# A change to a kernel

A Trainium2 kernel in raw Bass. Each change is traced through the code before it is run; then its result is given, and at the end why.

## The inputs

From the reference program:

~~~python
kernel_name = 'mk_sandwich_d1_jaxref_r8_130b8c'
~~~

The reference program's inputs, by name, type and shape:

~~~text
L0_attn_x: float32 [16, 512, 128]
L0_attn_Wq: float32 [128, 128]
L0_attn_bq: float32 [128]
L0_attn_Wk: float32 [128, 128]
L0_attn_bk: float32 [128]
L0_attn_Wv: float32 [128, 128]
L0_attn_bv: float32 [128]
L0_attn_Wp: float32 [128, 128]
L0_attn_bp: float32 [128]
L0_ffn_gate_w: float32 [128, 16]
L0_ffn_gate_b: float32 [16]
L0_ffn_w1: float32 [16, 128, 176]
L0_ffn_b1: float32 [16, 176]
L0_ffn_w3: float32 [16, 128, 176]
L0_ffn_b3: float32 [16, 176]
L0_ffn_w2: float32 [16, 176, 128]
L0_ffn_b2: float32 [16, 128]
L0_ffn_sw1: float32 [128, 352]
L0_ffn_sb1: float32 [352]
L0_ffn_sw3: float32 [128, 352]
L0_ffn_sb3: float32 [352]
L0_ffn_sw2: float32 [352, 128]
L0_ffn_sb2: float32 [128]
~~~

## The kernel

This version passes the check below. Parts that the changes do not touch are left out, as marked.

~~~python
from contextlib import ExitStack
import numpy as np
import concourse.bass as bass
from concourse import mybir
F32 = mybir.dt.float32
BF16 = mybir.dt.bfloat16
U32 = mybir.dt.uint32
I32 = mybir.dt.int32
ALU = mybir.AluOpType
ACT = mybir.ActivationFunctionType
AX = mybir.AxisListType
P = 128
NT = 4
NH, HS = 16, 8
HG = 4
NG = NH // HG
NPART = 3
# ... lines 18 to 27 left out
def free_ap(ap, dims, offset=0):
    return bass.AP(ap.tensor, ap.offset + offset, [list(ap.ap[0])] + [list(d) for d in dims])
class Steps:
    def __init__(self, sem, per):
        self.sem, self.per, self.k, self.base = sem, per, 0, 0
# ... lines 33 to 41 left out
def wait(eng, sem, value):
    if isinstance(value, int) and value <= 0:
        return
    eng.wait_ge(sem, value)
# ... lines 46 to 49 left out
P2_N = len(P2_UNITS)
FOLDED = 3 * NPART
LN_STEPS = 2 * NT
C_STEPS = LN_STEPS + 1
# ... lines 54 to 66 stand in the diff
    "third0@1 third1@1 stats@2 sin0@2 sin1@2 sin2@2 T@1 sin3@2 R@2 rstd@3 normal@3 third0@2 second@1 X@2 V Q@2 "
    "cos@2 third1@2 stats@3 sin0 T@2 X sin1 sin2 Q sin3 p0 R rstd p1 normal p2 p3 p4 cos p5 p6 second@2 p7 p8 p9 "
    "p10 p11 stats p12 T sin0@4 sin1@4 p13 p14 X@4 M0 p15 N0 second O0 Q@4 p16 sin2@4 p17 cos@4 third0 third1 sin3@4 "
# ... lines 70 to 79 stand in the diff
              rX=-1, rL=-1, choose=-1, rexp=-1, chosen=-1, K=-2, place=-2, U=-2, G=-2, H=-2, D=-2, d=-2)
FIRST, LAST = -1, 0
GROUPED = ("s", "v", "mask", "heads")
WIDE_STEPS = ("V", "X", "Q", "Y", "W", "T", "p", "rX", "rL", "U")
MISC_STEPS = ("heads", "M", "K")
SCORE_STEPS = dict(s=1, D=1)
class Step:
    def __init__(self, what, offset, group, n):
        self.what, self.offset, self.group, self.n = what, offset, group, n
def schedule(text):
    steps = []
    for word in text.split():
        name, _, moved = word.partition("@")
        what = name.rstrip("0123456789.")
        at = [int(d) for d in name[len(what):].split(".") if d]
        group = at.pop(0) if what in GROUPED else 0
        steps.append(Step(what, int(moved) if moved else OFFSET[what], group, at[0] if at else 0))
    return steps
class Ring:
    def __init__(self, B, uses, buffers):
        self.users, self.at, self.buffers = [], {}, buffers
# ... lines 101 to 108 left out
    def buffer(self, b, step, part=0):
        return self.at[self.key(b, step, part)] % self.buffers
    def before(self, b, step, part=0):
        n = self.at[self.key(b, step, part)] - self.buffers
        return self.users[n] if n >= 0 else None
FRONT, STEPS, REST = schedule(START), schedule(ORDER), schedule(DRAIN)
GATE = next(s for s in STEPS if s.what == "rL")
UPS = [s for s in STEPS if s.what == "U"]
def program(nc, x, Wq, bq, Wk, bk, Wv, bv, Wp, bp, gate_w, gate_b, w1, b1, w3, b3, w2, b2,
            sw1, sb1, sw3, sb3, sw2, sb2, cos, sin, out):
    B, T, C = x.shape
    E, _, INTER = w1.shape
    HALF = INTER // 2
    CH = [(c, min(P, sw1.shape[1] - c)) for c in range(0, sw1.shape[1], P)]
    NCH = len(CH)
# ... lines 124 to 126 left out
    NK = NT * TOPK
    SPARE = NBLK - TS
    WIDE_RING = Ring(B, lambda step: int(step.what in WIDE_STEPS), 2)
# ... lines 130 to 134 left out
    with ctx:
        def sb(name, shape, dt=F32):
            return ctx.enter_context(nc.sbuf_tensor(name, shape, dt))
        def sem(name):
            return ctx.enter_context(nc.semaphore(name))
# ... lines 140 to 144 left out
        wide = [ctx.enter_context(nc.psum_tensor(f"wide{n}", [P, 2, 512], F32)) for n in range(2)]
# ... lines 146 to 159 left out
        bp_rows = sb("bp_rows", [P, P], BF16)
# ... lines 161 to 173 left out
        rstd = sb("rstd", [P, NT])
# ... lines 175 to 269 left out
        row = lambda a: a.rearrange("(o n) -> o n", o=1)
        def iterations(eng, body):
# ... lines 272 to 275 left out
        def wide_free(eng, b, step):
            read_by = dict(V=v_ready, X=xnT_ready, Q=qk_biased, Y=yT_ready, W=z_biased, T=rest_ready,
                           rX=r_xT_ready, rL=r_biased)
            last = WIDE_RING.before(b, step)
            if last is None:
                return
            user, c, _ = last
# ... lines 283 to 289 stand in the diff
        def score_free(eng, b, step, part=0):
            last = SCORE_RING.before(b, step, part)
            if last is None:
                return
            user, c, _ = last
            if user.what == "s":
                eng.wait_ge(exp_done, (c * NG + user.group) * P2_N + user.n + 1)
            else:
                eng.wait_ge(s_out_ready, c + 1)
        def misc_free(eng, b, step):
# ... lines 300 to 302 left out
            user, c, _ = last
            if user.what == "heads":
                eng.wait_ge(y_ready, c * NG + user.group + 1)
            elif user.what == "M":
                eng.wait_ge(m_ready[user.n], c + 1)
            else:
                eng.wait_ge(k_masked, c + 1)
        def apart(eng):
            eng.sem_inc(waits_passed, 1)
# ... lines 312 to 320 left out
        sw2_sb = sb("sw2_sb", [P, NCH, P])
        sb3_half = sb("sb3_half", [P, NCH])
        sb3_col = sb("sb3_col", [P, NCH])
# ... lines 324 to 330 left out
        before = sb("before", [P, P], BF16)
        upto = sb("upto", [E, NPART, E], BF16)
        prior = sb("prior", [E, NPART, E], BF16)
        onesb = sb("onesb", [P, P], BF16)
# ... lines 335 to 341 stand in the diff
        lg = sb("lg", [P, NT, E])
        lmax = sb("lmax", [P, NT])
        ex = sb("ex", [P, NT, E])
        esum = sb("esum", [P, NT])
# ... lines 346 to 348 left out
        chosen = [sb(f"chosen{n}", [P, NK + 1, E], BF16) for n in range(2)]
        zr = [sb(f"zr{n}", [P, NT, ROW]) for n in range(2)]
        hT = sb("hT", [P, T])
# ... lines 352 to 366 left out
        s_aT = [sb(f"s_aT{c}", [P, T])[0:m] for c, (_, m) in enumerate(CH)]
        s_h = [sb(f"s_h{n}", [P, T]) for n in range(2)]
        s_th = [sb(f"s_th{n}", [P, T]) for n in range(2)]
        s_g = [sb(f"s_g{n}", [P, T]) for n in range(2)]
# ... lines 371 to 379 left out
        e_th = [view(s_th[n], F32, [INTER]) for n in range(2)]
        e_s = [view(s_h[n], F32, [INTER]) for n in range(2)]
        e_a = [view(s_th[n], F32, [INTER], INTER) for n in range(2)]
# ... lines 383 to 388 left out
        c_mv = [sb(f"c_mv{n}", [P, NT, 2]) for n in range(2)]
        f_rstd = sb("f_rstd", [P, NT])
        f_mv = sb("f_mv", [P, NT, 2])
        f_st = sb("f_st", [P, NT, 6])
# ... lines 393 to 399 stand in the diff
        r_rstd = sem("r_rstd")
        r_normalised = sem("r_normalised")
        r_transposed = sem("r_transposed")
# ... lines 403 to 427 left out
        rows_cleared = sem("rows_cleared")
        p_done = sem("p_done")
        bias_kept = sem("bias_kept")
# ... lines 431 to 433 left out
        s_gate_biased = sem("s_gate_biased")
# ... lines 435 to 438 left out
        e_matched = sem("e_matched")
        weights_ready = sem("weights_ready")
        ids_ready = sem("ids_ready")
# ... lines 442 to 448 stand in the diff
        e_transposed = sem("e_transposed")
        e_xT_ready = sem("e_xT_ready")
        e_up = sem("e_up")
# ... lines 452 to 463 left out
        c_varied = sem("c_varied")
        c_rooted = sem("c_rooted")
        c_shift = sem("c_shift")
# ... lines 467 to 473 stand in the diff
        assert GROUPS % ROUND == 0 and B == 2 * (ROUNDS - 1) and (E + 1) * CAP < 1 << 24 and B * T <= CAP - P
        token_v = token_d[0:TS * P, :].rearrange("(b p t k) c -> b p (t k c)", b=B, t=NT, p=P)
        def both(eng, sems, rounds, unit):
            for s in sems:
                eng.wait_ge(s, rounds // 2 * unit)
        def rounds(eng, body):
# ... lines 480 to 483 left out
        def _(sp):
# ... lines 485 to 487 left out
            for n, v in enumerate((bq, bk)):
                sp.dma_start(bqkv_bc[:, n * P:(n + 1) * P], row(v).to_broadcast([P, P])).then_inc(weights_in, 16)
            sp.dma_start(bv_col[:], bv.rearrange("(h o) -> h o", o=1)).then_inc(weights_in, 16)
            sp.dma_start(bp_bc[:], row(bp).to_broadcast([P, P])).then_inc(weights_in, 16)
            sp.dma_start(cos_sb[:], cos).then_inc(weights_in, 16)
# ... lines 493 to 498 left out
            def shuffle(b, e, half):
                hs_ = slice(half * NH // 2, (half + 1) * NH // 2)
                at = half * NH // 2 * T
                for a in range(NPART):
                    rows = slice(a * NPART * HS, (a + 1) * NPART * HS)
# ... lines 504 to 511 left out
            def body(i):
# ... lines 513 to 517 left out
                if exists(i, -1):
                    wait(sp, x1_ready, i - 1)
                    apart(sp)
                    sp.dma_start(xr[:], x_v[i - 1]).then_inc(xr_in, 16)
                if i > -4 and exists(i, 4):
                    wait(sp, xn_ready, i + 4)
# ... lines 524 to 527 left out
                if i == B - 2:
# ... lines 529 to 531 left out
                    sp.dma_start(w2_sb[HALF:HALF + 1, :, 1, :], b2.rearrange("(o e) d -> o e d", o=1)).then_inc(w2_in, 16)
                if i == B - 1:
                    sp.wait_ge(p2_scores, (B - 1) * P2_N * NG)
                    sp.dma_start(w13_sb[:, :, 0:INTER], w1.rearrange("e d h -> d e h")).then_inc(w13_in, 16)
# ... lines 536 to 575 left out
            def block_in(r, j):
# ... lines 577 to 582 left out
                _, rows = nc.values_load_multi_w_load_instructions(
# ... lines 584 to 618 left out
        def _(pool):
# ... lines 620 to 642 left out
            for matrix, compare in ((upto, ALU.is_ge), (prior, ALU.is_gt)):
                nc.gpsimd.affine_select(out=matrix[:], in_=matrix[:], compare_op=compare, fill=0.0, base=0,
                                        pattern=[[0, NPART], [1, E]], channel_multiplier=-1).then_inc(ident_ready, 1)
            def inverse_deviation(out_, var, added, before, done, sums=vareps):
                apart(pool)
                nc.gpsimd.tensor_scalar(sums[:, 0:out_.shape[1]], var, EPS, None, ALU.add).then_inc(added, 1)
# ... lines 649 to 651 left out
            def normalised(src, mv_, rstd_, dst, centred, done, b):
                nc.gpsimd.tensor_tensor(dst, src[:], free_ap(mv_[:, 0, :], [[2, NT], [0, P]]), ALU.subtract).then_inc(centred, 1)
                pool.wait_ge(centred, b + 1)
                nc.gpsimd.tensor_tensor(dst, dst, free_ap(rstd_[:], [[1, NT], [0, P]]), ALU.mult).then_inc(done, 1)
            def body(i):
                for step in (FRONT if i < 0 else STEPS if i < B else REST):
# ... lines 658 to 663 left out
                    elif step.what == "zrstd":
# ... lines 665 to 667 left out
                    elif step.what == "normal":
                        wait(pool, x_transposed, b)
                        pool.wait_ge(x_rstd, b + 1)
                        normalised(xt, mv, rstd, xn[:], x_centred, xn_ready, b)
                    elif step.what == "Z":
                        pool.wait_ge(z_rstd, b + 1)
                        normalised(z, mv2, rstd2, z[:], z_centred, z_ready, b)
                    elif step.what == "rnormal":
                        e = b % 2
                        wait(pool, d_out[e], until(b, e, 16 * NK))
                        apart(pool)
                        nc.gpsimd.iota(zr[e][:, :, P:P + 1].rearrange("p t c -> p (t c)"), pattern=[[TOPK, NT]],
                                       base=b * NT * TOPK * P, channel_multiplier=NT * TOPK,
# ... lines 681 to 694 stand in the diff
                            pool.wait_ge(places_ready, b + 1)
                            pool.wait_ge(row_ready, b + 1)
                            pool.wait_ge(row_numbered, b + 1)
                            pool.wait_ge(r_normalised, b + 1)
# ... lines 699 to 702 left out
                    elif step.what == "rrstd":
# ... lines 704 to 712 left out
                    elif step.what == "sin":
                        if n == 0:
# ... lines 715 to 717 left out
                            wait(pool, rotated, 2 * b)
                        nc.gpsimd.tensor_tensor(
# ... lines 720 to 722 left out
                            ALU.mult).then_inc(rope_sin, 1)
                    elif step.what == "R":
                        pool.wait_ge(rope_cos, b + 1)
                        pool.wait_ge(rope_sin, NT * (b + 1))
                        wait(pool, qk_transposed, b)
                        heads_first = [[P, NT], [HS, NH], [1, HS]]
                        for half in range(2):
                            nc.gpsimd.tensor_tensor(free_ap(rot[:, half * NT // 2, 0, :], [[P, NT], [1, NH], [NH, HS]]),
                                                    free_ap(ra[:, half * NT // 2, :], heads_first),
                                                    free_ap(rb[:, half * NT // 2, :], heads_first), ALU.add).then_inc(rotated, 1)
                    elif step.what == "residual":
                        pool.wait_ge(z_ready, b + 1)
                        pool.wait_ge(xr_in, 16 * (b + 1))
                        nc.gpsimd.tensor_tensor(z[:], z[:], xr[:], ALU.add).then_inc(x1_ready, 1)
# ... lines 737 to 758 left out
            def finish(b):
                pool.wait_ge(c_normal, NT * (b + 1))
                nc.gpsimd.tensor_tensor(z_all[:, b, :, :], z_all[:, b, :, :], x1_all[:, b, :, :], ALU.add).then_inc(c_ready, 1)
# ... lines 762 to 765 left out
                    finish(b - 1)
            finish(B - 1)
        @block.scalar
        def _(act):
# ... lines 770 to 780 stand in the diff
                         (gw_sb[:], gate_w), (gb_bc[:], row(gate_b).to_broadcast([P, E]))):
# ... lines 782 to 792 stand in the diff
                    b, g, n = i + step.offset, step.group, step.n
                    e = b % 2
                    if step.what in WIDE_STEPS:
                        unit = wide[WIDE_RING.buffer(b, step)]
                    if step.what == "splits":
                        act.wait_ge(bias_split, 1)
                        act.wait_ge(rows_cleared, 5)
# ... lines 800 to 806 stand in the diff
                        N = T - kb * P
                        act.wait_ge(p2_scores, b * P2_N * NG + u + 1)
                        wait(act, pv_done, (b * NG + g - 1) * NT + kb + 1)
                        nc.scalar.activation(free_ap(prob[kb][:, hs_[0], :], [[1, N * len(hs_)]]),
                                             score[SCORE_RING.buffer(b, step)][:, 0:N * len(hs_)],
                                             ACT.Exp, scale=SCALE).then_inc(exp_done, 1)
                    elif step.what == "v" and n == NT - 1:
                        act.wait_ge(pv_done, (b * NG + g + 1) * NT)
                        wait(act, heads_transposed, b * NG + g)
                        nc.scalar.activation(oT[:], heads_ps[:], ACT.Copy).then_inc(heads_copied, 1)
                    elif step.what == "M":
                        act.wait_ge(max_transposed[n], b + 1)
                        wait(act, m_in[n], 16 * NPART * b)
                        nc.scalar.activation(mparts[n][:, 0, :], misc[0:NH // 2 * NT, 0:P], ACT.Copy, scale=-1.0).then_inc(m_first[n], 1)
# ... lines 821 to 823 left out
                    elif step.what == "Y":
                        act.wait_ge(y_transposed, b + 1)
                        wait(act, projected, b)
                        nc.scalar.activation(yT[:], unit[:, 0, :], ACT.Copy).then_inc(yT_ready, 1)
                    elif step.what == "rX":
                        act.wait_ge(r_transposed, b + 1)
                        wait(act, s_gate_up, NCH * b)
                        wait(act, r_logits, b)
                        nc.scalar.activation(hT[:], unit[:, 0, :], ACT.Copy).then_inc(r_xT_ready, 1)
                    elif step.what == "U":
# ... lines 834 to 842 stand in the diff
                    elif step.what == "D":
                        act.wait_ge(s_down, b + 1)
                        wait(act, s_stored, 16 * b)
                        nc.scalar.activation(s_out[:], score[SCORE_RING.buffer(b, step)][:].rearrange("p (t c) -> p t c", t=NT),
                                             ACT.Copy).then_inc(s_out_ready, 1)
                    elif step.what == "rexp":
                        act.wait_ge(r_shifted, b + 1)
                        nc.scalar.activation(ex[:], lg[:], ACT.Exp).then_inc(r_exp, 1)
                    elif step.what == "W":
                        act.wait_ge(projected, b + 1)
                        wait(act, x1_out, 16 * b)
                        wait(act, r_centred, b)
                        nc.scalar.activation(z[:], unit[:, 0, :].rearrange("p (t c) -> p t c", t=NT),
                                             ACT.Copy).then_inc(z_biased, 1)
                    elif step.what == "V":
# ... lines 858 to 860 left out
                        wait(act, pv_done, (b - 1) * NG * NT)
                        nc.scalar.activation(free_ap(vext[e][:, 0, 0, :], [[NH * 32, NT], [32, NH], [1, HS]]),
                                             free_ap(unit[:, 0, :], [[P, NT], [HS, NH], [1, HS]]), ACT.Copy).then_inc(v_ready, 1)
                    elif step.what == "X":
                        act.wait_ge(x_transposed, b + 1)
                        wait(act, v_made, b - 2)
                        wait(act, qk_made, b - 2)
                        nc.scalar.activation(xnT[b % 3][:], unit[:, 0, :], ACT.Copy).then_inc(xnT_ready, 1)
                    elif step.what == "T":
                        act.wait_ge(qk_transposed, b + 1)
                        wait(act, parts_out, 16 * b)
                        nc.scalar.activation(parts[:, :, 0, :], unit[:], ACT.Copy).then_inc(part1_ready, 1)
# ... lines 873 to 887 left out
            def experts(r, j, last):
                for k in range(BG):
# ... lines 890 to 895 left out
                    nc.scalar.activation(e_th[k % 2][:], wide[k % 2][:, 0, 0:INTER], ACT.Tanh, scale=0.5).then_inc(e_tanh, 1)
# ... lines 897 to 902 left out
            for b in range(B):
                act.wait_ge(c_shift, b + 1)
                for t in range(NT):
                    nc.scalar.activation(z_all[:, b, t, :], z_all[:, b, t, :], ACT.Identity, bias=c_nmr[b % 2][:, t:t + 1],
                                         scale=c_rstd[b % 2][:, t:t + 1]).then_inc(c_normal, 1)
        @block.vector
        def _(dve):
            nc.vector.memset(chosen[0][:, NK, :], 0.0).then_inc(carry_cleared, 1)
            for n in range(2):
                nc.vector.memset(e_aT[n][P // 2:3 * P // 4, :, :], 1.0).then_inc(ones_filled, 1)
            for n in range(2):
                nc.vector.memset(vext[n], 0.0).then_inc(filled, 1)
# ... lines 915 to 922 stand in the diff
            def normalised_heads(i, g):
                dve.wait_ge(heads_transposed, i * NG + g + 1)
                hv = misc[:].rearrange("p (t h d) -> p t h d", t=NT, h=HG)
                if g == 0:
                    wait(dve, y_transposed, i)
                nc.vector.reciprocal(rinv[:].rearrange("p t (h o) -> p t h o", o=1), hv[:, :, :, HS:HS + 1]).then_inc(rinv_ready, 1)
                dve.wait_ge(rinv_ready, i * NG + g + 1)
                nc.vector.tensor_tensor(free_ap(y[:, 0, :], [[P, NT], [HS, HG], [1, HS]], g * HG * HS),
                                        hv[:, :, :, 0:HS],
                                        free_ap(rinv[:, 0, :], [[HG, NT], [1, HG], [0, HS]]),
                                        ALU.mult).then_inc(y_ready, 1)
# ... lines 934 to 947 left out
            def shifted_logits(b, unit):
                dve.wait_ge(r_logits, b + 1)
                gs.round(b)
                nc.vector.tensor_tensor(lg[:], unit[:, 0, 0:NT * E].rearrange("p (t e) -> p t e", t=NT),
                                             over_tiles(gb_bc[:], 0, [[1, E]]), ALU.add).then_inc(r_biased, 1)
# ... lines 953 to 955 left out
            def choose(b):
# ... lines 957 to 969 left out
                wait(dve, k_ranked, b - 1)
                link(nc.vector.tensor_tensor(
                    chosen[e][:, 0:NK, :].rearrange("p (t k) e -> p t k e", k=TOPK),
                    free_ap(iota_e[:], [[0, NT], [0, TOPK], [1, E]]),
                    free_ap(topi[:, 0, :], [[8, NT], [1, TOPK], [0, E]]), ALU.is_equal))
                wait(dve, d_out[e], until(b, e, 16 * NK))
# ... lines 976 to 978 left out
                wait(dve, k_ranked, b)
                with nc.allow_low_precision("whole numbers up to 128"):
                    nc.vector.tensor_reduce(chosen[1 - e][:, NK, :], chosen[e][:].rearrange("p c e -> p e c"), axis=AX.X,
# ... lines 982 to 988 stand in the diff
                bs.did(nc.vector.tensor_tensor(bias_rest, bias_f, bias_parts[:, 0, :], ALU.subtract))
                dve.wait_ge(bias_step, 2)
                bs.did(nc.vector.tensor_copy(bias_parts[:, 1, :], bias_rest))
                dve.wait_ge(bias_step, 3)
                nc.vector.tensor_tensor(bias_parts[:, 2, :], bias_rest, bias_parts[:, 1, :], ALU.subtract).then_inc(bias_split, 1)
                dve.wait_ge(ident_ready, N_IDENT)
                nc.vector.tensor_scalar(regionb[:], region[:], 1.0 / P, None, ALU.mult).then_inc(region_ready, 1)
# ... lines 996 to 999 left out
            def tails_and_blocks():
                dve.wait_ge(p_total, 1)
                nc.vector.tensor_tensor(tail_row[:], heads_ps[:, P:P + E], region[:], ALU.add).then_inc(p_done, 1)
                pstep(nc.vector.tensor_scalar(n_f[:], heads_ps[0:E, 0:1], float(P - 1), None, ALU.add))
# ... lines 1004 to 1010 left out
                nc.vector.tensor_scalar(past[:], iota_blk[0:NPART * E, :], last_blk[:, 0:1], None, ALU.is_ge).then_inc(p_past, 1)
                dve.wait_ge(p_past, 1)
                dve.wait_ge(rows_cleared, 5)
# ... lines 1014 to 1016 left out
            def rows_and_experts():
                dve.wait_ge(p_experts, 1)
                nc.vector.scalar_tensor_tensor(out=blk_row[:], in0=score[1][:, 0:NBLK], scalar=float(P), in1=iota_row[:],
                                               op0=ALU.mult, op1=ALU.add).then_inc(p_done, 1)
# ... lines 1021 to 1023 left out
            def body(i):
                for step in (FRONT if i < 0 else STEPS if i < B else REST):
# ... lines 1026 to 1029 left out
                    if step.what in WIDE_STEPS:
                        unit = wide[WIDE_RING.buffer(b, step)]
                    if step.what == "splits":
                        splits()
                    elif step.what == "fold":
                        dve.wait_ge(weights_in, N_W)
                        nc.vector.tensor_copy(bv_all, free_ap(bv_col[:], [[0, P]])).then_inc(bv_spread, 1)
                        dve.wait_ge(bv_projected, 1)
                        nc.vector.tensor_tensor(bp_bc[:], bp_bc[:], misc[:, 0:P], ALU.add).then_inc(bp_folded, 1)
                        dve.wait_ge(rows_cleared, 5)
                        for r in range(NPART):
                            rows = slice(32 * r, 32 * (r + 1))
# ... lines 1042 to 1044 left out
                            nc.vector.tensor_copy(bp_rows[rows, :], bp_part[rows, :]).then_inc(bp_folded, 1)
                            if r < NPART - 1:
                                nc.vector.tensor_tensor(bp_bc[:], bp_bc[:], bp_part[:], ALU.subtract).then_inc(bp_folded, 1)
                    elif step.what == "place":
                        dve.wait_ge(k_ranked, b + 1)
                        nc.vector.tensor_tensor(place_e[:], misc[:, 0:NK * E].rearrange("p (c e) -> p c e", e=E),
                                                chosen[e][:, 0:NK, :], ALU.mult).then_inc(k_masked, 1)
                        dve.wait_ge(k_masked, b + 1)
                        nc.vector.tensor_reduce(place_f[:], place_e[:], axis=AX.X, op=ALU.add).then_inc(k_step, 1)
                        wait(dve, d_out[e], until(b, e, 16 * NK))
                        dve.wait_ge(k_step, b + 1)
# ... lines 1056 to 1065 stand in the diff
                        rows_and_experts()
                    elif step.what == "rstats":
                        rs.round(b)
                        dve.wait_ge(x1_ready, b + 1)
                        statistics(rs, z, f_st, f_mv)
                        rs.closed()
                    elif step.what == "choose":
                        if b == 0:
                            dve.wait_ge(f_fw, N_FW)
# ... lines 1075 to 1081 stand in the diff
                    elif step.what == "stats":
                        ln1.round(b)
                        dve.wait_ge(x_in, 16 * (b + 1))
                        statistics(ln1, xt, st, mv)
                        ln1.closed()
                    elif step.what == "Q":
# ... lines 1088 to 1090 left out
                        wait(dve, rope_sin, NT * b)
                        nc.vector.tensor_tensor(qk[:], unit[:].rearrange("p a (t c) -> p (a t) c", c=2 * P),
                                                free_ap(bqkv_bc[:], [[0, NT], [1, 2 * P]]), ALU.add).then_inc(qk_biased, 1)
                    elif step.what == "cos":
# ... lines 1095 to 1097 left out
                        wait(dve, rotated, 2 * b)
                        nc.vector.tensor_tensor(free_ap(ra[:, 0, :], [[2 * P, NT], [HS, 2 * NH], [1, HS]]),
                                                free_ap(qk[:, 0, :], [[2 * P, NT], [HS, 2 * NH], [1, HS]]),
                                                free_ap(cos_sb[:, 0, :], [[HS, NT], [0, 2 * NH], [1, HS]]),
                                                ALU.mult).then_inc(rope_cos, 1)
                    elif step.what == "T":
                        dve.wait_ge(part1_ready, b + 1)
                        wait(dve, part3_ready, 2 * b)
                        nc.vector.tensor_tensor(rest[:], unit[:], parts[:, :, 0, :], ALU.subtract).then_inc(rest_ready, 1)
                    elif step.what == "p":
                        j, hs_ = P1_UNITS[n % len(P1_UNITS)]
                        dve.wait_ge(p1_scores, b * P1_N + n + 1)
                        if n % (P1_N // 2) == 0:
                            wait(dve, max_transposed[n // (P1_N // 2)], b)
                        L = (j + 1) * P
# ... lines 1113 to 1116 left out
                    elif step.what == "N":
                        dve.wait_ge(m_first[n], b + 1)
                        nc.vector.scalar_tensor_tensor(out=misc[0:NH // 2 * NT, P:2 * P], in0=misc[0:NH // 2 * NT, 0:P], scalar=-1.0,
                                                       in1=mparts[n][:, 0, :], op0=ALU.mult, op1=ALU.subtract).then_inc(m_rest[n], 1)
# ... lines 1121 to 1133 left out
            def expert_out(n, k, r, j):
# ... lines 1135 to 1137 left out
                nc.vector.tensor_scalar(e_y[j][:, k, :], wide[n % 2][:, 1, 0:P], e_w[j][:, k:k + 1], None,
                                        ALU.mult).then_inc(e_ready, 1)
# ... lines 1140 to 1178 left out
            def combine(b):
# ... lines 1180 to 1191 left out
                nc.vector.tensor_scalar(c_vareps[b % 2][:], c_mv[b % 2][:].rearrange("p t s -> p (t s)")[:, 1:2 * NT:2], EPS, None,
                                        ALU.add).then_inc(c_varied, 1)
            def shift(b):
# ... lines 1195 to 1197 left out
                nc.vector.scalar_tensor_tensor(out=c_nmr[b % 2][:], in0=c_mv[b % 2][:].rearrange("p t s -> p (t s)")[:, 0:2 * NT:2],
                                               scalar=-1.0, in1=c_rstd[b % 2][:], op0=ALU.mult, op1=ALU.mult).then_inc(c_shift, 1)
# ... lines 1200 to 1205 left out
        def _(pe):
            pe.wait_ge(ident_ready, N_IDENT)
            pe.wait_ge(filled, 4)
            def body(i):
                for step in (FRONT if i < 0 else STEPS if i < B else REST):
# ... lines 1211 to 1214 left out
                    if step.what in WIDE_STEPS:
                        unit = wide[WIDE_RING.buffer(b, step)]
# ... lines 1217 to 1220 left out
                    elif step.what == "K":
# ... lines 1222 to 1232 left out
                        nc.tensor.matmul(o, onesb[:], every(chosen[e][:, NK, :], NK), start=False, stop=True).then_inc(k_ranked, 1)
                    elif step.what == "counts":
                        pe.wait_ge(heads_copied, B * NG)
                        counts = chosen[B % 2][:, NK, :]
                        nc.tensor.matmul(heads_ps[0:E, 0:1], counts, onesb[:, 0:1], start=True, stop=True)
                        nc.tensor.matmul(heads_ps[:, P:P + E], onesb[:], counts, start=True, stop=True).then_inc(p_total, 1)
                    elif step.what == "ends":
                        pe.wait_ge(p_blocks, 1)
                        pe.wait_ge(p_done, 1)
                        for o, w in ((heads_ps[0:NPART * E, 2 * P:2 * P + 1], upto), (heads_ps[0:NPART * E, 2 * P + 1:2 * P + 2], prior)):
                            last = nc.tensor.matmul(o, w[:].rearrange("s r e -> s (r e)"), nblk_b[:], start=True, stop=True)
                        last.then_inc(p_ends, 1)
                    elif step.what == "rows":
# ... lines 1246 to 1248 left out
                        for o, w in ((score[0], onesb[0:E, :]), (score[1], spare_b[:])):
                            last = nc.tensor.matmul(o[:, 0:NBLK], w, past[0:E, :], start=True, stop=True)
                        last.then_inc(p_experts, 1)
                    elif step.what == "U":
                        at, m = CH[n]
                        if n == 0:
# ... lines 1255 to 1272 stand in the diff
                        nc.tensor.matmul(o[:], onesb[:], free_ap(sb2_rows[:], [[0, NT], [1, P]]), start=True, stop=False)
                        for t in range(NT):
                            for c, (_, m) in enumerate(CH):
                                last = nc.tensor.matmul(o[:, t * P:(t + 1) * P], s_aT[c][:, t * P:(t + 1) * P], sw2_sb[0:m, c, :],
                                                        start=False, stop=(t == NT - 1 and c == NCH - 1))
                        last.then_inc(s_down, 1)
                    elif step.what == "s":
                        kb, hs_ = P2_UNITS[n]
                        u = g * P2_N + n
                        N = T - kb * P
                        if n == 0 and g % (NG // 2) == 0:
                            pe.wait_ge(m_in[g // (NG // 2)], 16 * NPART * (b + 1))
                        score_free(pe, b, step)
                        for k, h4 in enumerate(hs_):
                            h = g * HG + h4
                            last = nc.tensor.matmul(score[SCORE_RING.buffer(b, step)][:, k * N:(k + 1) * N],
                                                    k4[e][0:SROWS, h, kb * P:(kb + 1) * P], q4[e][0:SROWS, h, kb * P:T],
                                                    start=True, stop=True)
                        last.then_inc(p2_scores, 1)
                    elif step.what == "v":
                        pe.wait_ge(masked, (b * NG + g) * NT + n + 1)
                        if n == 0:
                            wait(pe, heads_copied, b * NG + g)
# ... lines 1296 to 1315 left out
                    elif step.what == "p":
# ... lines 1317 to 1319 left out
                        L = (j + 1) * P
                        for k, h4 in enumerate(hs_):
                            h = n // len(P1_UNITS) * HG + h4
                            at = k * L
# ... lines 1324 to 1482 left out
~~~

## The check

Each version is built for the chip and then run in the instruction-level simulator with its race detector on. The run must end, and the outputs must be finite and agree with the reference within bounds. A version can fail by a data race, a semaphore race, a deadlock, NaN or inf, wrong values, a read of memory that it has not written, or a refusal by the build. The simulator fills memory that was never written with NaN and refuses most reads of bytes that still belong to an earlier tile. The race detector takes semaphore waits and drains, with what follows from them, as order. Queue order serves between TensorE's matmuls and transposes, except in the row-tile case below; on another engine it does not order a compute instruction's write after an earlier compute instruction's read, whatever the distance. It also counts as data races, when nothing orders them, two engines on one PSUM bank and 32-partition quadrant, reads included; two matmuls from different row tiles of one tiling mode into one bank and quadrant; and two Pool instructions in which different Q7 cores both read or both write the same 16 partitions, the cores being counted from each operand's start partition. A wait on an engine's compute instruction covers its earlier compute instructions. Most reads of SBUF or PSUM bytes last written under another tensor's name are refused, padding included.

## Change 1, to the kernel above

~~~diff
--- before.py
+++ after.py
@@ -54,13 +54,13 @@
 Z_STEPS = LN_STEPS
 ORDER = (
     "s0.0 p19@0 s0.1 R p20@0 s0.2 v3.1@-1 v3.2@-1 v3.3@-1 s0.3 p21@0 s0.4 heads3@-1 p22@0 mask0.1 s0.5 s0.6 p23@0 "
-    "chosen@-2 H0 mask0.2 v0.0 s0.7 s0.8 d0 G0 Y U0 p0 s0.9 s0.10 K p1 place mask0.3 s1.0 W s1.1 d1 p2 mask1.0 "
-    "s1.2 p3 s1.3 zrstd zstats v0.1 p4 s1.4 s1.5 U1 s1.6 s1.7 V v0.2 M1@0 Z v0.3 mask1.1 N1@0 s1.8 G1 O1@0 stats residual "
-    "s1.9 p5 p6 heads0 s1.10 v1.0 v1.1 s2.0 rstd mask1.2 d2 mask1.3 p7 s2.1 mask2.0 s2.2 normal p8 rrstd rnormal "
-    "s2.3 p9 s2.4 mask2.1 s2.5 rstats T v1.2 mask2.2 v1.3 s2.6 p10 mask2.3 s2.7 second H1 v2.0 s2.8 third0 "
-    "mask3.0 p11 s2.9 heads1 p12 U2 s2.10 G2 p13 s3.0 rX s3.1 H2 d3 mask3.1 d4 v2.1 v2.2 mask3.2 s3.2 third1 "
-    "mask3.3 sin0@4 X@4 sin1@4 s3.3 rL s3.4 d5 v2.3 M0 choose N0 p14 Q@4 O0 s3.5 s3.6 v3.0 mask0.0@1 p15 s3.7 p16 s3.8 "
-    "rexp D s3.9 cos@4 sin2@4 p17 d6 p18 sin3@4 s3.10 heads2 d7 "
+    "chosen@-2 mask0.2 v0.0 s0.7 s0.8 d0 G0 Y U0 p0 H0 s0.9 s0.10 K p1 place mask0.3 s1.0 W s1.1 d1 p2 mask1.0 "
+    "s1.2 p3 s1.3 zrstd zstats v0.1 p4 s1.4 s1.5 U1 s1.6 s1.7 V v0.2 M1@0 Z v0.3 mask1.1 N1@0 s1.8 G1 O1@0 H1 "
+    "stats residual s1.9 p5 p6 heads0 s1.10 v1.0 v1.1 s2.0 rstd mask1.2 d2 mask1.3 p7 s2.1 mask2.0 s2.2 normal p8 "
+    "rrstd rnormal s2.3 p9 s2.4 mask2.1 s2.5 rstats T v1.2 mask2.2 v1.3 s2.6 p10 mask2.3 s2.7 second v2.0 s2.8 "
+    "third0 mask3.0 p11 s2.9 heads1 p12 U2 s2.10 G2 p13 H2 s3.0 rX s3.1 d3 mask3.1 d4 v2.1 v2.2 mask3.2 s3.2 "
+    "third1 mask3.3 sin0@4 X@4 sin1@4 s3.3 rL s3.4 d5 v2.3 M0 choose N0 p14 Q@4 O0 s3.5 s3.6 v3.0 mask0.0@1 p15 "
+    "s3.7 p16 s3.8 rexp D s3.9 cos@4 sin2@4 p17 d6 p18 sin3@4 s3.10 heads2 d7 "
 )
 START = (
     "stats@1 rstd@1 X@1 normal@1 sin0@1 sin1@1 Q@1 sin2@1 cos@1 splits@1 fold@1 sin3@1 R@1 rstd@2 normal@2 "
@@ -70,10 +70,10 @@
     "mask0.0@1 p18 "
 )
 DRAIN = (
-    "v3.1@-1 v3.2@-1 v3.3@-1 chosen@-2 heads3@-1 K place Y d0 d1 W d2 zstats U0 G0 zrstd Z d3 U1 residual G1 H0 "
-    "rstats U2 rrstd rnormal rX rL G2 choose rexp H1 d4 d5 H2 d6 d7 chosen K@-1 counts@-1 place@-1 blocks@-1 "
-    "ends@-1 D d0@-1 d1@-1 d2@-1 d3@-1 d4@-1 d5@-1 d6@-1 d7@-1 U0@-1 rows@-1 U1@-1 U2@-1 G0@-1 G1@-1 H0@-1 G2@-1 "
-    "H1@-1 H2@-1 D@-1 "
+    "v3.1@-1 v3.2@-1 v3.3@-1 chosen@-2 heads3@-1 K place Y d0 d1 W d2 zstats U0 G0 zrstd Z d3 U1 residual G1 "
+    "rstats H0 H1 U2 rrstd rnormal rX rL G2 choose H2 rexp d4 d5 d6 d7 chosen K@-1 counts@-1 place@-1 blocks@-1 "
+    "ends@-1 D d0@-1 d1@-1 d2@-1 d3@-1 d4@-1 d5@-1 d6@-1 d7@-1 U0@-1 rows@-1 U1@-1 U2@-1 G0@-1 H0@-1 G1@-1 H1@-1 "
+    "G2@-1 H2@-1 D@-1 "
 )
 OFFSET = dict(stats=4, rstd=4, normal=4, X=3, Q=3, cos=3, sin=3, R=3, T=3, second=3, third=3, V=1, p=1, M=1, N=1, O=1, s=0, v=0,
               mask=0, heads=0, Y=-1, W=-1, zstats=-1, zrstd=-1, Z=-1, residual=-1, rstats=-1, rrstd=-1, rnormal=-1,
@@ -283,7 +283,7 @@
             if user.what == "p":
                 eng.wait_ge(p1_max, c * P1_N + user.n + 1)
             elif user.what == "U":
-                eng.wait_ge(s_silu, c * NCH + user.n + 1)
+                eng.wait_ge(s_up_gated, c * NCH + user.n + 1)
                 eng.wait_ge(s_gate_biased, c * NCH + user.n + 1)
             else:
                 eng.wait_ge(read_by[user.what], c + 1)
@@ -335,7 +335,8 @@
         bias_rows = sb("bias_rows", [P, 2 * INTER], BF16)
         blk_own = sb("blk_own", [P, NBLK], BF16)
         sb2_rows = sb("sb2_rows", [P, P], BF16)
-        sb1_rows = sb("sb1_rows", [P, 2 * INTER], BF16)
+        sb1_half = sb("sb1_half", [P, NCH])
+        sb1_col = sb("sb1_col", [P, NCH])
         bias_f = view(prob[0], F32, [WIDE])[0:E + 1]
         bias_rest = view(prob[1], F32, [WIDE])[0:E + 1]
         bias_parts = view(prob[2], BF16, [NPART, WIDE])[0:E + 1]
@@ -393,7 +394,7 @@
         f_fw = sem("f_fw")
         bias_step = sem("bias_step")
         bias_split = sem("bias_split")
-        sb3_halved = sem("sb3_halved")
+        sb13_halved = sem("sb13_halved")
         bias_in = sem("bias_in")
         r_step = sem("r_step")
         r_vareps = sem("r_vareps")
@@ -442,7 +443,7 @@
         d_out = [sem("d_out_even"), sem("d_out_odd")]
         s_up = sem("s_up")
         s_tanh = sem("s_tanh")
-        s_silu = sem("s_silu")
+        s_up_gated = sem("s_up_gated")
         s_gated = sem("s_gated")
         s_down = sem("s_down")
         e_in = [sem(f"e_in{n}") for n in range(ROUND)]
@@ -467,7 +468,7 @@
         c_normal = sem("c_normal")
         c_ready = sem("c_ready")
         c_stored = sem("c_stored")
-        N_FW = 16 * (6 + NCH)
+        N_FW = 16 * (6 + 2 * NCH)
         N_IDENT = 11
         GROUPS = NBLK // BG
         ROUNDS = GROUPS // ROUND
@@ -681,14 +682,6 @@
                                        allow_small_or_imprecise_dtypes=True).then_inc(row_numbered, 1)
                         pool.wait_ge(r_rstd, b + 1)
                         normalised(z, f_mv, f_rstd, zr[e][:, :, 0:P], r_centred, r_normalised, b)
-                    elif step.what == "H":
-                        f = (b * NCH + n) % 2
-                        m = CH[n][1]
-                        pool.wait_ge(s_silu, b * NCH + n + 1)
-                        pool.wait_ge(s_gate_biased, b * NCH + n + 1)
-                        if n == 0:
-                            wait(pool, s_down, b)
-                        nc.gpsimd.tensor_tensor(s_aT[n], s_h[f][0:m], s_g[f][0:m], ALU.mult).then_inc(s_gated, 1)
                     elif step.what == "d":
                         e = b % 2
                         if n == 0:
@@ -770,11 +763,6 @@
             act.wait_ge(ident_ready, N_IDENT)
             for n in range(2):
                 act.dma_start(k4[n][ROWS:SROWS, :, :], free_ap(onesb[0:NPART, :], [[0, NH * NT], [1, P]])).then_inc(rows_filled, 16)
-            act.dma_start(bias_f[0:E, 0:INTER], b1).then_inc(bias_in, 16)
-            act.dma_start(bias_f[0:E, INTER:2 * INTER], b3).then_inc(bias_in, 16)
-            act.dma_start(bias_f[0:E, 2 * INTER:], b2).then_inc(bias_in, 16)
-            act.dma_start(bias_f[E:E + 1, 0:2 * INTER], row(sb1)).then_inc(bias_in, 16)
-            act.dma_start(bias_f[E:E + 1, 2 * INTER:], row(sb2)).then_inc(bias_in, 16)
             for w, s in ((sw1_sb[:], sw1), (sw3_sb[:], sw3),
                          (sw2_sb[:, 0:NCH - 1, :], sw2[0:(NCH - 1) * P, :].rearrange("(c h) d -> h c d", h=P)),
                          (sw2_sb[0:CH[-1][1], NCH - 1, :], sw2[CH[-1][0]:, :]),
@@ -782,11 +770,17 @@
                 act.dma_start(w, s).then_inc(f_fw, 16)
             for c, (at, m) in enumerate(CH):
                 act.dma_start(sb3_col[0:m, c:c + 1], sb3[at:at + m].rearrange("(h o) -> h o", o=1)).then_inc(f_fw, 16)
+                act.dma_start(sb1_col[0:m, c:c + 1], sb1[at:at + m].rearrange("(h o) -> h o", o=1)).then_inc(f_fw, 16)
+            act.wait_ge(rows_cleared, 5)
+            act.dma_start(bias_f[0:E, 0:INTER], b1).then_inc(bias_in, 16)
+            act.dma_start(bias_f[0:E, INTER:2 * INTER], b3).then_inc(bias_in, 16)
+            act.dma_start(bias_f[0:E, 2 * INTER:], b2).then_inc(bias_in, 16)
+            act.dma_start(bias_f[E:E + 1, 2 * INTER:], row(sb2)).then_inc(bias_in, 16)
             act.dma_start(sorted_d[E * CAP:, :].rearrange("(n p) c -> p n c", p=P),
                           free_ap(blank[:], [[1, SPARE], [1, ROW]], SPARE)).then_inc(spare_filled, 16)
             def body(i):
                 if i == 0:
-                    act.wait_ge(bias_kept, 16 * 3 * NPART)
+                    act.wait_ge(bias_kept, 16 * 2 * NPART)
                 for step in (FRONT if i < 0 else STEPS if i < B else REST):
                     if not exists(i, step.offset):
                         continue
@@ -800,7 +794,6 @@
                         for r in range(NPART):
                             act.dma_start(bias_rows[r * E:(r + 1) * E, :], bias_parts[0:E, r, 0:2 * INTER]).then_inc(bias_kept, 16)
                             act.dma_start(sb2_rows[r:r + 1, :], bias_parts[E:E + 1, r, 2 * INTER:]).then_inc(bias_kept, 16)
-                            act.dma_start(sb1_rows[r:r + 1, :], bias_parts[E:E + 1, r, 0:2 * INTER]).then_inc(bias_kept, 16)
                     elif step.what == "s":
                         kb, hs_ = P2_UNITS[n]
                         u = g * P2_N + n
@@ -834,9 +827,10 @@
                         f, m = (b * NCH + n) % 2, CH[n][1]
                         act.wait_ge(s_up, b * NCH + n + 1)
                         if b == 0 and n == 0:
-                            act.wait_ge(sb3_halved, NCH)
+                            act.wait_ge(sb13_halved, 2 * NCH)
                         wait(act, s_gated, b * NCH + n - 1)
-                        nc.scalar.activation(s_th[f][0:m], unit[0:m, 0, :], ACT.Tanh, scale=0.5).then_inc(s_tanh, 1)
+                        nc.scalar.activation(s_th[f][0:m], unit[0:m, 0, :], ACT.Tanh, scale=0.5,
+                                             bias=sb1_half[0:m, n:n + 1]).then_inc(s_tanh, 1)
                         act.wait_ge(s_gate_up, b * NCH + n + 1)
                         nc.scalar.activation(s_g[f][0:m], unit[0:m, 1, :], ACT.Identity, scale=0.5,
                                              bias=sb3_half[0:m, n:n + 1]).then_inc(s_gate_biased, 1)
@@ -915,8 +909,8 @@
             dve.wait_ge(filled, 2)
             for n in range(2):
                 nc.vector.memset(vext[n][:, :, :, HS:HS + 1], 1.0).then_inc(filled, 1)
-            for rows in (bias_rows, sb1_rows, sb2_rows, blk_own, bp_rows):
-                nc.vector.memset(rows[:], 0.0).then_inc(rows_cleared, 1)
+            for rows in (bias_rows[:], sb2_rows[:], blk_own[:], bp_rows[:], bias_f):
+                nc.vector.memset(rows, 0.0).then_inc(rows_cleared, 1)
             dve.wait_ge(filled, 4)
             ln1 = Steps(xn_step, LN_STEPS)
             zs = Steps(z_step, Z_STEPS)
@@ -982,7 +976,7 @@
                                             op=ALU.add).then_inc(r_chosen, 1)
                 gs.closed()
             def splits():
-                dve.wait_ge(bias_in, 16 * 5)
+                dve.wait_ge(bias_in, 16 * 4)
                 bs = Steps(bias_step, 3)
                 bs.did(nc.vector.tensor_copy(bias_parts[:, 0, :], bias_f))
                 dve.wait_ge(bias_step, 1)
@@ -1056,10 +1050,17 @@
                         nc.vector.tensor_copy(places[e][:], place_f[:]).then_inc(places_ready, 1)
                     elif step.what == "G":
                         f, m = (b * NCH + n) % 2, CH[n][1]
-                        dve.wait_ge(s_tanh, b * NCH + n + 1)
-                        nc.vector.scalar_tensor_tensor(out=s_h[f][0:m], in0=s_th[f][0:m], scalar=1.0,
-                                                       in1=wide[WIDE_RING.buffer(b, UPS[n])][0:m, 0, :],
-                                                       op0=ALU.add, op1=ALU.mult).then_inc(s_silu, 1)
+                        dve.wait_ge(s_gate_biased, b * NCH + n + 1)
+                        nc.vector.scalar_tensor_tensor(out=s_h[f][0:m], in0=wide[WIDE_RING.buffer(b, UPS[n])][0:m, 0, :],
+                                                       scalar=sb1_col[0:m, n:n + 1], in1=s_g[f][0:m],
+                                                       op0=ALU.add, op1=ALU.mult).then_inc(s_up_gated, 1)
+                    elif step.what == "H":
+                        f, m = (b * NCH + n) % 2, CH[n][1]
+                        dve.wait_ge(s_up_gated, b * NCH + n + 1)
+                        if n == 0:
+                            wait(dve, s_down, b)
+                        nc.vector.scalar_tensor_tensor(out=s_aT[n], in0=s_th[f][0:m], scalar=1.0, in1=s_h[f][0:m],
+                                                       op0=ALU.add, op1=ALU.mult).then_inc(s_gated, 1)
                     elif step.what == "blocks":
                         tails_and_blocks()
                     elif step.what == "rows":
@@ -1075,7 +1076,9 @@
                             dve.wait_ge(ident_ready, N_IDENT)
                             for c, (_, m) in enumerate(CH):
                                 nc.vector.tensor_scalar(sb3_half[0:m, c:c + 1], sb3_col[0:m, c:c + 1], 0.5, None,
-                                                        ALU.mult).then_inc(sb3_halved, 1)
+                                                        ALU.mult).then_inc(sb13_halved, 1)
+                                nc.vector.tensor_scalar(sb1_half[0:m, c:c + 1], sb1_col[0:m, c:c + 1], 0.5, None,
+                                                        ALU.mult).then_inc(sb13_halved, 1)
                         shifted_logits(b, wide[WIDE_RING.buffer(b, GATE)])
                     elif step.what == "chosen":
                         choose(b)
@@ -1255,18 +1258,14 @@
                             pe.wait_ge(r_xT_ready, b + 1)
                             if b == 0:
                                 pe.wait_ge(f_fw, N_FW)
-                        if b == 0 and n == 0:
-                            pe.wait_ge(bias_kept, 16 * 3 * NPART)
-                        nc.tensor.matmul(unit[0:m, 0, :], sb1_rows[:, at:at + m], free_ap(onesb[:], [[0, NT], [1, P]]), start=True,
-                                         stop=False)
                         for part, (w, done) in enumerate(((sw1_sb, s_up), (sw3_sb, s_gate_up))):
-                            nc.tensor.matmul(unit[0:m, part, :], w[:, at:at + m], hT[:], start=(part == 1),
+                            nc.tensor.matmul(unit[0:m, part, :], w[:, at:at + m], hT[:], start=True,
                                              stop=True).then_inc(done, 1)
                     elif step.what == "D":
                         if b == B - 1:
                             pe.wait_ge(p_done, 4)
                         if b == 0:
-                            pe.wait_ge(bias_kept, 16 * 3 * NPART)
+                            pe.wait_ge(bias_kept, 16 * 2 * NPART)
                         score_free(pe, b, step)
                         pe.wait_ge(s_gated, NCH * (b + 1))
                         o = score[SCORE_RING.buffer(b, step)]
~~~

### Trace

1. Hunks in order.
 - ORDER and DRAIN: the `H` steps move, and so change place relative to G, p and U.
 - `wide_free`: a U user is now released by `s_up_gated` instead of `s_silu`; `s_gate_biased` stays.
 - Buffers: `sb1_rows` goes; `sb1_half` and `sb1_col`, both [P, NCH], arrive.
 - Semaphores: `sb3_halved` becomes `sb13_halved`, `s_silu` becomes `s_up_gated`. N_FW becomes 16*(6+2*NCH).
 - Pool: `H` is removed.
 - ACT: the bias_f DMAs move after `rows_cleared` and drop from 5 to 4; sb1 column DMAs are added; `bias_kept` falls to 16*2*NPART; Tanh gains a bias.
 - DVE: `bias_f` is memset in place of sb1_rows; `splits` waits for 64; G is rewritten; H is added; halving of sb1 is added.
 - PE: the bias matmul and its wait go; both U matmuls use start=True; D waits for the new `bias_kept`.

2. Arithmetic. Let g = w1x and u = w3x. ACT computes th = tanh(0.5g + 0.5b1), with scale 0.5 and bias `sb1_half`, as `func(scale * in + bias)`. It also computes s_g = 0.5u + 0.5b3. G gives (g + b1)*s_g, and H gives (th + 1) times that. The product is (g+b1)*0.5*(1+tanh((g+b1)/2))*(u+b3), which is silu times the up branch. The bias formerly added by the PE is now present in both places that need it, so the values agree.

3. Start-up counts. The weight list holds sw1, sw3, two sw2 pieces, gate_w and gate_b: 6 DMAs. The column loop adds 2*NCH, matching N_FW. `bias_in` receives b1, b3, b2 and sb2: 4*16 = 64, matching `16 * 4`. `bias_kept` receives two DMAs for each of three r: 96 = 16*2*3. ACT's gate at i == 0 and PE's D wait both ask for 96. `rows_cleared` still gets five increments: bias_rows, sb2_rows, blk_own, bp_rows, bias_f.

4. Is part of `bias_f` unwritten when `splits` copies it? Row E, columns 0:2*INTER, no longer gets a DMA. `nc.vector.memset(rows, 0.0)` with `bias_f` writes all of rows 0:E+1 under that view's name. The DMAs that overwrite parts come after `act.wait_ge(rows_cleared, 5)`, so memset and DMA are ordered. DVE's memsets wait only on `filled`, which its own shown memsets raise, so ACT's new early wait has no return path through ACT. The copy itself waits for bias_in 64, reached only when all four have landed.

5. sb1 columns. `sb1_col[0:m, c]` is written by DMA under f_fw. DVE waits `f_fw` N_FW in `choose` at b == 0, then makes `sb1_half` and `sb3_half`: 2*NCH increments. ACT at U, b == 0, n == 0 waits for 2*NCH. That step has offset -2, an iteration after the -1 halving, so no cycle. G also reads `sb1_col`, after DVE's own f_fw wait. Every reader slices 0:m, so the unfilled tail of the last chunk is never touched.

6. Operand rules. G has one PSUM input (`wide[...][0:m, 0, :]`), an SBUF [m,1] scalar and SBUF in1; the Trainium skill's PSUM page allows at most one tensor input from PSUM on VectorE. H uses SBUF only. All start at partition 0. Both U matmuls stay within their own bank: T columns each, part 0 and part 1 at 512 fp32 apart.

7. PSUM order. ACT's Tanh reads bank 0 after `s_up`, while PE may write bank 1 for part 1: different banks. Identity reads bank 1 after `s_gate_up`. G reads bank 0 after `s_gate_biased`, which follows Tanh on ACT, so ACT and DVE do not meet there. G dropped its `s_tanh` wait; the wait on ACT's later instruction covers the earlier Tanh. Reuse of the wide buffer waits for `s_up_gated` and `s_gate_biased`, covering all three readers.

8. SBUF reuse, unit k = b*NCH+n, f = k % 2. Can G of unit k overwrite `s_h[f]` while H of k-2 reads it? Both are on DVE, where queue order does not serve. ACT's U waits `s_gated` ≥ k-1, which is H of k-2 finished, before it raises `s_gate_biased` to k+1; G waits for that. The chain orders it. The same ACT wait guards `s_th[f]` (last reader H k-2) and `s_g[f]` (last reader G k-2, before that H). For k = 0 and 1 there is no earlier user. G to H is closed by `dve.wait_ge(s_up_gated, ...)`; th is visible through G's s_gate_biased wait. `s_aT` is guarded by `wait(dve, s_down, b)` at n == 0, which holds for n = 1, 2 as well.

9. Deadlock in ORDER. DVE meets G0 before U0 in the list. It waits for ACT's U0; ACT needs PE's Y and U0, and those need wide buffers released by p23 (earlier on DVE) and by Y (ACT). ACT's U0 wants `s_gated` ≥ 3b-1 (with NCH 3), met by the previous block. U1 wants 3b, which is H2 of the previous block. U2 wants 3b+1, H0 of this block, and H0 stands after p0, long before U2. PE's p1 needs G0, already passed by then. H0's s_down wait needs D of the previous iteration, which PE reaches without any later DVE step.

10. Deadlock in DRAIN. First group: U0 G0, U1 G1, H0 H1, U2; U2's tanh needs H0, already queued and free. rX reuses U1's buffer and rL reuses U2's: G2 follows rL in the list, but DVE has nothing between that waits for rL, and `choose` comes after G2. H2 precedes D. Last group: `U0 rows U1 U2 G0 H0 G1 H1 G2 H2 D`. PE's U2 waits for G0; DVE's `rows` needs PE's rows matmul, which lies before U2; then G0 and H0 run and release both PE and ACT. H0 needs s_down of B-2's D, earlier in DRAIN. No cycle.

11. Waits that left with Pool's H: s_silu, s_gate_biased, s_down. The Pool steps printed in full, such as normal, Z, residual and R, name their own producers; the inner lines of `d` are partly left out and are not judged. PE's dropped bias_kept wait guarded only the removed sb1_rows in U, and D still has its own.

12. Expert-phase aliases: e_th and e_a overlay s_th, e_s overlays s_h. H on DVE is now the last reader of both. PE's final D waits `s_gated` = NCH*B, and expert matmuls follow on PE; the inner ACT waits are left out, but any wait on those matmuls carries H with it.

13. Weighing. Nothing printed fails: counts agree, values agree, and each moved access has a wait. The riskiest new access is G's write of `s_h[f]` after H's read on the same engine, closed by `wait(act, s_gated, b * NCH + n - 1)` ahead of `s_gate_biased`. The remaining doubt lies in hidden lines using a renamed semaphore or old count. A pass is forecast.

Verdict before the run: it passes the check (chance of passing: 84 in 100).

### Result

The version passed the check. It also gave the right result on a Trainium2 chip.

## Why change 1 passed

A near version failed with a data race:

~~~text
RaceCondition: Single-core race (core 0)
WRITE(s_th0) without proper synchronization with prior op READ(s_th0) which is DVE instruction #1459, but this WRITE is only synchronized with DVE instructions through #1458.
Prior Instruction I-12375 : DVE TensorScalarPtr wait:S[s_down]>=14 out=[dt.float32@s_aT0_set:[[512, 128], [1, 512]]] in=[dt.float32@s_th0_set:[[512, 128], [1, 512]], 1, dt.float32@s_h0_set:[[512, 128], [1, 512]]] op0=AluOpType.add reverse0=False op1=AluOpType.mult reverse1=False apply_transpose=False is_tensor_scalar_addr=False is_scalar_tensor_tensor=True is_tensor_tensor_scan=False negate_second_output=False  update:S[s_gated]++1
[cut]
~~~

From that version to this one:

~~~diff
--- before.py
+++ after.py
@@ -72,5 +72,5 @@
 DRAIN = (
     "v3.1@-1 v3.2@-1 v3.3@-1 chosen@-2 heads3@-1 K place Y d0 d1 W d2 zstats U0 G0 zrstd Z d3 U1 residual G1 "
-    "rstats H1 H0 U2 rrstd rnormal rX rL G2 choose H2 rexp d4 d5 d6 d7 chosen K@-1 counts@-1 place@-1 blocks@-1 "
+    "rstats H0 H1 U2 rrstd rnormal rX rL G2 choose H2 rexp d4 d5 d6 d7 chosen K@-1 counts@-1 place@-1 blocks@-1 "
     "ends@-1 D d0@-1 d1@-1 d2@-1 d3@-1 d4@-1 d5@-1 d6@-1 d7@-1 U0@-1 rows@-1 U1@-1 U2@-1 G0@-1 H0@-1 G1@-1 H1@-1 "
     "G2@-1 H2@-1 D@-1 "
~~~

The count on `s_gated`, which the change keeps while it moves H to DVE and to other places in the lists, is where this could most easily break. ACT's `wait(act, s_gated, b * NCH + n - 1)` assumes that H steps finish in unit order: it must mean that the H of unit k-2, the last reader of `s_th[f]`, is done.

The first DRAIN group's `H0 H1 U2` keeps that true. The message's `S[s_down]>=14` gives b = 14. With NCH = 3, `s_gated` stands at 42 before the group, and U2 (unit 44, f = 0) waits for 14*3+2-1 = 43. H0, unit 42 and also f = 0, makes it 43, so its read of `s_th0` is over before Tanh writes there.

The near version had `H1 H0 U2`. There H1 raised the count to 43 and released Tanh with H0 still unordered. The message agrees: the prior read is I-12375, DVE #1459, writing `s_aT0` from `s_th0`, and the WRITE is synchronized only through #1458, likely H1. The writing instruction is cut off; likely it is U2's Tanh.

The deciding rule comes from the code: a counting wait covers the first so many increments in DVE's order, not a named step. The message confirms it.

The trace in hindsight. Step 8 decided it, with step 9's placing of H0: "ACT's U waits `s_gated` ≥ k-1, which is H of k-2 finished" is true here because every list issues H0, H1, H2 in order. That condition was not written out; step 10 did read `H0 H1` ahead of U2, the pair the near version swapped.

Step 9 is false in "released by p23 (earlier on DVE) and by Y (ACT)": with two buffers, Y takes p22's and U0 takes p23's, both released by DVE's `p1_max`. The no-cycle finding stands.

The other numbers recount: 64, 96, N_FW, and the waits 3b-1, 3b and 3b+1. Steps 11 and 12 rested partly on left-out lines (`d` and the expert waits); the pass settles those doubts for the checker, and the right result was also seen on the chip.

To carry over. When steps that raise one counting semaphore are moved in a schedule, check in every list, the drain included, that they still run in the order the waiter's count assumes, so that the count reached means the last reader of that buffer has finished.
